# A change to a kernel

A Trainium2 kernel in Tile for eight cores. Each change is traced through the code before it is run; then its result is given, and at the end why.

## The inputs

From the reference program:

~~~python
kernel_name = 'mk_rec_standalone_d1_rec_40f637'
_drawn_inputs = setup_float32
def setup_float32(seed: int = 0):
    np.random.seed(seed)
    _w = jnp.asarray
    def _rec_inputs():
        import jax
        import jax.numpy as jnp
        _rk = jax.random.key(0)
        r_x = 7.22013e-05 + 1.00017 * jax.random.normal(jax.random.fold_in(_rk, 1), (4096, 512), jnp.float32)
        return r_x
    r_x = _rec_inputs()
    def _L0_rec_setup():
        import jax, jax.numpy as jnp
        import numpy as np
        IN, H1, H2, H3, H4, OUT = (512, 2048, 2048, 1024, 512, 1)
        key = jax.random.key(0)
        ks = jax.random.split(key, 12)
        def lin(k, fan_in, fan_out):
            bound = 1.0 / np.sqrt(fan_in)
            k1, k2 = jax.random.split(k)
            W = jax.random.uniform(k1, (fan_out, fan_in), jnp.float32, -bound, bound)
            b = jax.random.uniform(k2, (fan_out,), jnp.float32, -bound, bound)
            return (W, b)
        x = jax.random.normal(ks[0], (16384, IN), jnp.float32)
        cross_w = jnp.ones((IN,), jnp.float32)
        cross_b = jnp.zeros((IN,), jnp.float32)
        W1, b1 = lin(ks[1], IN, H1)
        W2, b2 = lin(ks[2], H1, H2)
        W3, b3 = lin(ks[3], H2, H3)
        W4, b4 = lin(ks[4], H3, H4)
        Wo, bo = lin(ks[5], H4, OUT)
        return {'x': x, 'cross_w': cross_w, 'cross_b': cross_b, 'W1': W1, 'b1': b1, 'W2': W2, 'b2': b2, 'W3': W3, 'b3': b3, 'W4': W4, 'b4': b4, 'Wo': Wo, 'bo': bo}
    _L0_rec_all = _L0_rec_setup()
    _L0_rec_in = {k: v for k, v in _L0_rec_all.items() if k in ('cross_w', 'cross_b', 'W1', 'b1', 'W2', 'b2', 'W3', 'b3', 'W4', 'b4', 'Wo', 'bo', )}
    del _L0_rec_all
    return {
        "r_x": r_x,
        "L0_rec_cross_w": _L0_rec_in["cross_w"],
        "L0_rec_cross_b": _L0_rec_in["cross_b"],
        "L0_rec_W1": _L0_rec_in["W1"],
        "L0_rec_b1": _L0_rec_in["b1"],
        "L0_rec_W2": _L0_rec_in["W2"],
        "L0_rec_b2": _L0_rec_in["b2"],
        "L0_rec_W3": _L0_rec_in["W3"],
        "L0_rec_b3": _L0_rec_in["b3"],
        "L0_rec_W4": _L0_rec_in["W4"],
        "L0_rec_b4": _L0_rec_in["b4"],
        "L0_rec_Wo": _L0_rec_in["Wo"],
        "L0_rec_bo": _L0_rec_in["bo"],
    }
def setup_float32(seed=0):
    import zlib
    import numpy as np
    out = dict(_drawn_inputs(seed))
    spreads = {'L0_rec_cross_w': (1.0, 0.2), 'L0_rec_cross_b': (0.0, 0.8)}
    factors = {'L0_rec_b1': 27.041, 'L0_rec_b2': 8.0, 'L0_rec_b3': 8.0, 'L0_rec_b4': 4.327}
    for name, (base, spread) in spreads.items():
        noise = np.random.default_rng([zlib.crc32(name.encode()), seed]).standard_normal(out[name].shape)
        drawn = base * np.exp(spread * noise) if base else spread * noise
        out[name] = jnp.asarray(drawn.astype(out[name].dtype))
    for name, factor in factors.items():
        out[name] = (out[name] * factor).astype(out[name].dtype)
    return out
def setup_inputs():
    return {k: jnp.asarray(v).astype(jnp.bfloat16) for k, v in setup_float32(0).items()}
~~~

## The kernel

This version passes the check below.

~~~python
from concourse import mybir
BF = mybir.dt.bfloat16
F32 = mybir.dt.float32
ACT = mybir.ActivationFunctionType
ALU = mybir.AluOpType
ET = mybir.EngineType
P = 128
T = 512
H = 256
def input_shard_spec():
    return {"r_x": (("core_a", "core_b", "hbm"), None)}
def kernel(tc, ins, outs):
    nc = tc.nc
    out = outs[0]
    x = ins["r_x"]
    W1, W2, W3, W4 = [ins["L0_rec_W%d" % i] for i in (1, 2, 3, 4)]
    with (
        tc.sbuf_pool(name="const", bufs=1) as cp,
        tc.sbuf_pool(name="raw", bufs=6) as rp,
        tc.sbuf_pool(name="sums", bufs=2) as sp,
        tc.sbuf_pool(name="first", bufs=4) as gp,
        tc.sbuf_pool(name="left", bufs=1) as lp,
        tc.sbuf_pool(name="right", bufs=2) as ip,
        tc.sbuf_pool(name="small", bufs=1) as qp,
        tc.sbuf_pool(name="tmp", bufs=2) as tp,
        tc.sbuf_pool(name="scl", bufs=4) as hp,
        tc.sbuf_pool(name="out", bufs=3) as yp,
        tc.psum_pool(name="ps", bufs=8) as pp,
        tc.manual_schedule(),
    ):
        def bank(dtype=F32, n=T, p=P):
            return pp.tile([p, n], dtype, name="ps", tag="ps")
        def four(t, o, n):
            return t[:, o : o + 4 * n].rearrange("p (k n) -> p k n", k=4)
        xh = ip.tile([P, 8 * T], BF, name="right12", tag="right12")
        xT = [four(xh, s * 4 * H, H) for s in (0, 1)]
        w1 = []
        wlow = rp.tile([P, 8 * T], BF, name="wlow", tag="raw")
        whigh = rp.tile([P, 8 * T], BF, name="whigh", tag="raw")
        def load_w1(r, n):
            t = four(whigh, 4 * (r - 1024), n) if n == T else four(wlow, 4 * r, n)
            nc.sync.dma_start_transpose(out=t, in_=W1[r : r + n, :])
            for m in range(n // P):
                w1.append(t[:, :, m * P : (m + 1) * P])
        nc.sync.dma_start_transpose(out=xT[0][:], in_=x[0:H, :])
        load_w1(0, 256)
        nc.sync.dma_start_transpose(out=xT[1][:], in_=x[H:T, :])
        load_w1(256, 256)
        load_w1(512, 256)
        load_w1(768, 256)
        load_w1(1024, 512)
        load_w1(1536, 512)
        raws = []
        for Wl, pairs in ((W2, 8), (W3, 4)):
            for i in range(pairs):
                t = rp.tile([P, 16, 2 * P], BF, name="raw", tag="raw")
                nc.sync.dma_start_transpose(out=t[:], in_=Wl[i * 256 : (i + 1) * 256, :])
                raws.append(t)
        w4 = rp.tile([P, 8, T], BF, name="w4", tag="raw")
        nc.sync.dma_start_transpose(out=w4[:], in_=W4[:, :])
        crow = cp.tile([8, P], BF, name="crow")
        nc.gpsimd.dma_start(out=crow[0:4, :], in_=ins["L0_rec_cross_w"][:].rearrange("(k p) -> k p", p=P))
        nc.gpsimd.dma_start(out=crow[4:8, :], in_=ins["L0_rec_cross_b"][:].rearrange("(k p) -> k p", p=P))
        ident = cp.tile([64, 64], BF, name="ident")
        nc.gpsimd.memset(ident[:], 1.0)
        nc.gpsimd.affine_select(
            out=ident[:], in_=ident[:], compare_op=ALU.is_equal, fill=0.0, base=0,
            pattern=[[-1, 64]], channel_multiplier=1,
        )
        prow = cp.tile([64, P], BF, name="prow")
        off = {}
        r = 0
        for n in ("b1", "b2", "b3", "b4", "Wo"):
            v = ins["L0_rec_" + n]
            src = v[:, :].flatten() if n == "Wo" else v[:]
            k = src.shape[0] // P
            nc.gpsimd.dma_start(out=prow[r : r + k, :], in_=src.rearrange("(k p) -> k p", p=P))
            off[n] = r
            r += k
        npar = r
        bo = cp.tile([1, 1], BF, name="bo")
        nc.gpsimd.dma_start(out=bo[:], in_=ins["L0_rec_bo"][:].unsqueeze(1))
        z = cp.tile([P, T], BF, name="z")
        nc.vector.memset(z[:], 0.0)
        warm = bank()
        for _ in range(6):
            nc.tensor.matmul(warm[:], lhsT=z[:, 0:P], rhs=z[:], start=True, stop=True)
        zf = cp.tile([P, 1], F32, name="zf")
        nc.scalar.activation(zf[:], z[:, 0:1], ACT.Relu)
        cps = bank(BF, 8)
        nc.tensor.transpose(cps[:], crow[:], ident[0:8, 0:8])
        cwb = cp.tile([P, 8], BF, name="cwb")
        nc.vector.tensor_copy(cwb[:], cps[:])
        cbb = cwb[:, 4:8]
        nc.tensor.matmul(warm[:, 0:H], lhsT=z[:, 0:P], rhs=z[:, 0:H], start=True, stop=True)
        cbf = cp.tile([P, 4], F32, name="cbf")
        nc.vector.tensor_copy(cbf[:], cps[:, 4:8])
        xl = ip.tile([P, 8 * T // 2], F32, name="right12", tag="right12")
        xw1 = xl[:, 0:T].rearrange("p (s t) -> p s t", s=2)
        l1t = xl[:, T : 3 * T]
        h0 = [four(xh, (2 + s) * 4 * H, H) for s in (0, 1)]
        def cross(s):
            xw = bank()
            for k in range(4):
                nc.tensor.matmul(xw[:, 0:H], lhsT=cwb[:, k : k + 1].to_broadcast([P, P]), rhs=xT[s][:, k, :], start=k == 0, stop=k == 3)
            return xw
        def widen(s, xw):
            nc.scalar.activation(xw1[:, s, :], xw[:, 0:H], ACT.Identity, bias=1.0)
        def scale(s, ks):
            for k in ks:
                t = hp.tile([P, H], F32, name="h0t", tag="h0t")
                nc.vector.tensor_tensor(out=t[:], in0=xw1[:, s, :], in1=xT[s][:, k, :], op=ALU.mult)
                if k:
                    nc.scalar.activation(h0[s][:, k, :], t[:], ACT.Identity, bias=cbf[:, k : k + 1])
                else:
                    nc.gpsimd.tensor_scalar(
                        out=h0[s][:, k, :], in0=t[:], scalar1=cbf[:, k : k + 1], scalar2=None, op0=ALU.add
                    )
        par = cp.tile([P, 64], F32, name="par")
        parb = cp.tile([P, 64], BF, name="parb")
        def params():
            pt = bank(BF, 64)
            nc.tensor.transpose(pt[:, :npar], prow[:npar, :], ident[:npar, :npar])
            nc.vector.tensor_copy(par[:, :npar], pt[:, :npar])
            return pt
        c1 = cp.tile([P, 2], F32, name="c1")
        def l1(j, s, rhs):
            ps = bank()
            for m in (0, 1):
                for k in range(4):
                    nc.tensor.matmul(
                        ps[:, m * H : (m + 1) * H], lhsT=w1[2 * j + m][:, k, :], rhs=rhs[s][:, k, :],
                        start=m == k == 0, stop=k == 3, skip_group_check=True,
                    )
            return ps
        def l1_bias():
            ps = bank(n=2)
            for m in (0, 1):
                for k in range(4):
                    nc.tensor.matmul(
                        ps[:, m : m + 1], lhsT=w1[m][:, k, :], rhs=cbb[:, k : k + 1], start=k == 0, stop=k == 3,
                        skip_group_check=True,
                    )
            return ps
        def l1_unscaled(ps, s):
            t = l1t[:, s * T : (s + 1) * T].rearrange("p (m t) -> p m t", m=2)
            nc.vector.tensor_tensor(
                out=t, in0=ps[:].rearrange("p (m t) -> p m t", m=2),
                in1=xw1[:, s : s + 1, :].to_broadcast([P, 2, H]), op=ALU.mult,
            )
            return t
        def half(h, m, c):
            return h[:, m // 2, 2 * c + m % 2, :]
        def l1_evac(src, j, s, bias):
            for m in (0, 1):
                nc.scalar.activation(
                    half(h1, 2 * j + m, s), src[:, m * H : (m + 1) * H], ACT.Relu,
                    bias=bias[:, m : m + 1],
                )
        def l1_b(j):
            b = off["b1"] + 2 * j
            return par[:, b : b + 2]
        FORMS = (
            (0, 0, 1, 1, ALU.add), (1, 0, 0, 0, ALU.subtract), (0, 0, 0, 1, ALU.add), (1, 0, 1, 1, ALU.add),
            (0, 1, 1, 1, ALU.subtract),
        )
        class Right:
            def __init__(self, h, d):
                self.h, self.d = h, d
                self.in12 = self.in5 = None
            def t13(self, j):
                nc.vector.tensor_tensor(
                    out=self.d[:, j, 0:2, :], in0=self.h[:, j, 2:4, :], in1=self.h[:, j, 0:3:2, :], op=ALU.subtract
                )
            def t2(self, j):
                nc.vector.tensor_tensor(
                    out=self.d[:, j, 2, :], in0=self.h[:, j, 3, :], in1=self.d[:, j, 0, :], op=ALU.subtract
                )
            def t4(self, j):
                nc.vector.tensor_tensor(
                    out=self.d[:, j, 3, :], in0=self.h[:, j, 1, :], in1=self.d[:, j, 2, :], op=ALU.subtract
                )
            def tops(self, j):
                return [(512, lambda: self.t13(j)), (256, lambda: self.t2(j)), (256, lambda: self.t4(j))]
            def tsum(self, j):
                for n, fn in self.tops(j):
                    fn()
            def ops12(self, k0, k1, lo, hi, eng):
                if self.in12 is None:
                    self.in12 = ip.tile([P, 8 * T], BF, name="right12", tag="right12")[:].rearrange(
                        "p (x k n t) -> p x k n t", x=2, k=4, n=4
                    )
                if k1 > k0 + 1:
                    o = self.in12[:, lo, k0:k1]
                    h = self.h[:, 2 * k0 : 2 * k1, lo, :].rearrange("p (k r) (c t) -> p k r c t", r=2, c=2)
                else:
                    o = self.in12[:, lo:hi, k0]
                    h = self.h[:, 2 * k0 : 2 * k1, lo:hi, :].rearrange("p r x (c t) -> p x r c t", c=2)
                return self.four(o, h, eng)
            def ops5(self, k0, k1, eng):
                if self.in5 is None:
                    self.in5 = ip.tile([P, 4 * T], BF, name="right5", tag="right5")[:].rearrange(
                        "p (k n t) -> p k n t", k=4, n=4
                    )
                d = self.d[:, 2 * k0 : 2 * k1, 0, :].rearrange("p (k r) (c t) -> p k r c t", r=2, c=2)
                return self.four(self.in5[:, k0:k1], d, eng)
            def inner12(self, *a):
                for n, fn in self.ops12(*a):
                    fn()
            def four(self, o, b, eng):
                n = o.shape[1] * P
                sub = lambda o, x, y: lambda: eng.tensor_tensor(out=o, in0=x, in1=y, op=ALU.subtract)
                return [
                    (2 * n, sub(o[:, :, 0:2, :], b[:, :, :, 1, :], b[:, :, 0, :, :])),
                    (n, sub(o[:, :, 2, :], b[:, :, 1, 1, :], o[:, :, 0, :])),
                    (n, sub(o[:, :, 3, :], b[:, :, 1, 0, :], o[:, :, 2, :])),
                ]
        h1 = cp.tile([P, 8, 4, H], BF, name="h1")
        da, db = [cp.tile([P, 8, 4, H], BF, name=n) for n in ("da", "db")]
        R1 = Right(h1, da)
        class WSums:
            def __init__(self, t):
                self.t, self.n = t, t.shape[1] // 2
                self.s = {}
                self.a = [[t[:, c::2, r * P : (r + 1) * P] for c in (0, 1)] for r in (0, 1)]
            def sum(self, n, eng):
                pool = gp if n == 1 else sp
                self.s[n] = pool.tile([P, 8, P], BF, name="s%d" % n, tag="s%d" % n)
                a, s = self.a, self.get
                i0, i1, op = {
                    1: lambda: (a[1][0], a[1][1], ALU.add), 2: lambda: (s(1), a[0][0], ALU.subtract),
                    3: lambda: (a[0][0], a[1][0], ALU.subtract), 4: lambda: (a[0][1], s(2), ALU.subtract),
                }[n]()
                eng.tensor_tensor(out=s(n), in0=i0, in1=i1, op=op)
            def get(self, n):
                return self.s[n][:, : self.n, :]
        class Left:
            def __init__(self, wa, wb, kind, tag=None):
                self.w, self.kind = (wa, wb), kind
                self.x = x = 2 if kind == 12 else 1
                tag = tag or ("left12" if kind == 12 else "left5")
                self.s = lp.tile([P, 4 * x * T], BF, name=tag, tag=tag)[:].rearrange(
                    "p (n k x m) -> p n k x m", n=4, k=4, x=x
                )
            def a(self, i, r):
                w = self.w[i]
                if self.kind == 5:
                    return w.get(1)[:, r::2, :].unsqueeze(2)
                return w.t[:, :, 0:P].rearrange("p (k r x) m -> p r k x m", r=2, x=2)[:, r, :, : self.x, :]
            def sum(self, n, eng):
                s, a = self.s, self.a
                i0, i1, op = {
                    1: lambda: (a(1, 0), a(1, 1), ALU.add), 2: lambda: (s[:, 0], a(0, 0), ALU.subtract),
                    3: lambda: (a(0, 0), a(1, 0), ALU.subtract), 4: lambda: (a(0, 1), s[:, 1], ALU.subtract),
                }[n]()
                eng.tensor_tensor(out=s[:, n - 1], in0=i0, in1=i1, op=op)
        COL, STEP, HOP = 0.000512, 0.068, 0.1
        def cost(n):
            return STEP + n * 0.00052
        class Flow:
            def __init__(self, ve):
                self.pe, self.ve, self.ae = 0.0, ve, 0.0
                self.jobs, self.outs, self.n = [], [], 0
            def job(self, key, n, fn, at=0.0, prio=0):
                self.chain(key, [(n, fn)], at, prio)
            def chain(self, key, ops, at=0.0, prio=0, n=None, after=()):
                if n is None:
                    self.n += 1
                    n = self.n
                self.jobs.append((prio, n, key, cost(ops[0][0]), at, ops, after))
                self.jobs.sort(key=lambda j: j[:2])
            def run(self, j):
                self.jobs.remove(j)
                prio, n, key, c, at, ops, after = j
                self.need(*after)
                ops[0][1]()
                self.ve = max(self.ve, at) + c
                if ops[1:]:
                    self.chain(key, ops[1:], self.ve + 0.13, prio, n)
            def need(self, *keys):
                while True:
                    todo = [j for j in self.jobs if j[2] in keys]
                    if not todo:
                        return
                    self.run(min(todo, key=lambda j: (j[4] > self.ve, j[0], j[1])))
            def fill(self, upto):
                while self.jobs:
                    ready = [j for j in self.jobs if j[4] <= self.ve and not any(i[2] in j[6] for i in self.jobs)]
                    if not ready:
                        at = min(j[4] for j in self.jobs if j[4] > self.ve)
                        if at >= upto:
                            return
                        self.ve = at
                        continue
                    if self.ve + ready[0][3] > upto + SLACK:
                        return
                    self.run(ready[0])
            def vec(self, r, n, out, in0, in1, op=ALU.add):
                self.fill(r)
                nc.vector.tensor_tensor(out=out, in0=in0, in1=in1, op=op)
                self.ve = max(self.ve, r) + cost(n)
            def copy(self, o, i, r=None):
                r = max(r or 0.0, self.pe) + HOP
                self.flush(r)
                nc.scalar.copy(o, i)
                n = i.shape[-1]
                self.ae = max(self.ae, r) + 0.05 + n * 0.00083
                return self.ae + HOP
            def out(self, r, fn, then=None):
                self.outs.append((r, fn, then))
                self.outs.sort(key=lambda o: o[0])
            def flush(self, r):
                while self.outs and max(self.ae, self.outs[0][0]) + 0.37 <= r + 0.05:
                    t, fn, then = self.outs.pop(0)
                    fn()
                    self.ae = max(self.ae, t) + 0.37
                    if then:
                        then(self.ae + HOP)
        SLACK = 0.15
        F = Flow(0.0)
        def f32t(name):
            return tp.tile([P, H], F32, name=name, tag=name)
        def small(name):
            return qp.tile([P, P], F32, name=name, tag=name)
        def matmuls(ps, lhs, rhs, ks, n, start):
            for k in ks:
                nc.tensor.matmul(
                    ps, lhsT=lhs(k), rhs=rhs(k), start=start and k == 0, stop=k == n - 1, skip_group_check=True
                )
                F.pe += rhs(k).shape[-1] * COL
        def inner(x, X, L, R, i):
            al, ar, bl, br = [X[p][:, q * P : (q + 1) * P] for p in "ab" for q in (0, 1)]
            lone = x == 2
            S = lambda n: lambda k: L.s[:, n - 1, k, i, :]
            A = lambda p, r: lambda k: L.a(p, r)[:, k, i, :]
            src = R.d[:, :, 0, :] if x == 5 else R.h[:, :, x - 1, :]
            B = lambda r, c: lambda k: src[:, 2 * k + r, c * P : (c + 1) * P]
            D = lambda n: lambda k: (R.in5 if x == 5 else R.in12[:, x - 1])[:, k, {1: 0, 3: 1, 2: 2, 4: 3}[n], :]
            f, u2 = [small("%s%d" % (n, x)) for n in ("f", "w")]
            mul = lambda ps, lhs, rhs, start=False: matmuls(ps, lhs, rhs, range(4), 4, start)
            pu = qp.tile([P, H], F32, name="u%d" % x, tag="u%d" % x)
            u1 = pu[:, P:H]
            mul(bl, A(0, 0), B(0, 0), lone)
            F.copy(pu[:, 0:P] if lone else al, bl)
            yield
            mul(ar, S(1), D(1))
            F.copy(f[:], ar)
            yield
            mul(bl, S(2), D(2))
            F.copy(u1, bl)
            yield
            mul(al, A(0, 1), B(1, 0))
            yield
            if not lone:
                mul(ar, S(4), B(1, 1))
                F.vec(F.pe + HOP, P, ar, u1, ar)
                yield
            mul(bl, S(3), D(3))
            t = F.copy(u2[:], bl)
            yield
            if lone:
                mul(ar, S(4), B(1, 1))
                yield
            mul(bl, A(1, 1), D(4))
            if lone:
                F.vec(F.pe + HOP, H, X["a"], pu[:], X["a"])
            F.vec(max(t, F.pe + HOP), P, br, u2[:], f[:])
            yield
        class Pair:
            def __init__(self, key, ws, R, hn, i, b0, X):
                self.key, self.ws, self.R, self.hn, self.i, self.X = key, ws, R, hn, i, X
                self.lo, self.hi = 2 * i, 2 * i + 1
                self.bl, self.bh = [par[:, b0 + m : b0 + m + 1] for m in (self.lo, self.hi)]
                self.t = {}
                self.at = {}
                self.start2 = True
            def mul(self, m, ps, start, ks=None):
                ws, h, d, t = self.ws, self.R.h, self.R.d, self.ws.t
                s = {3: 4, 5: 1, 6: 2, 7: 3}.get(m)
                F.need((self.key, s))
                lhs = {
                    1: lambda k: t[:, 2 * k, 0:P], 2: lambda k: t[:, 2 * k + 1, 0:P],
                    4: lambda k: t[:, 2 * k + 1, P : 2 * P],
                }.get(m, lambda k: ws.get(s)[:, k, :])
                rhs = {
                    1: lambda k: h[:, k, 0, :], 2: lambda k: h[:, k, 1, :], 3: lambda k: h[:, k, 3, :],
                    4: lambda k: d[:, k, 3, :], 5: lambda k: d[:, k, 0, :], 6: lambda k: d[:, k, 2, :],
                    7: lambda k: d[:, k, 1, :],
                }[m]
                matmuls(ps, lhs, rhs, ks or range(ws.n), ws.n, start)
            def out(self, r, c, src, t):
                def fn():
                    nc.scalar.activation(
                        half(self.hn, self.hi if r else self.lo, c), src, ACT.Relu,
                        bias=self.bh if r else self.bl,
                    )
                F.out(t, fn, lambda t: self.done(r, c, t))
            def done(self, r, c, t):
                pass
            def hold(self, n):
                self.t[n] = f32t("c%d" % n)
                self.at[n] = F.copy(self.t[n][:], self.X[1 if n > 5 else n], None)
            def add(self, r, c, n, src, t):
                y = yp.tile([P, H], F32, name="y", tag="y")
                F.vec(max(t, self.at[n]), H, y[:], self.t[n][:], src)
                self.out(r, c, y[:], F.ve + HOP + 0.3)
            def step(self, m, part=None):
                n = self.ws.n
                ks = {None: range(n), 0: range(n // 2), 1: range(n // 2, n)}[part]
                X = self.X[{1: 1, 5: 5, 2: 2, 6: 1, 3: 5, 7: 1, 4: 1}[m]]
                self.mul(m, X, m in (1, 5) or m == 2 and self.start2, ks)
                if part == 0:
                    return
                if m in (6, 7):
                    self.hold(m)
                if m == 3:
                    self.add(0, 1, 6, X, F.pe + HOP)
                if m == 7:
                    self.add(1, 1, 7, self.t[5][:], 0.0)
                if m == 4:
                    self.out(1, 0, X, F.pe + HOP)
        x0w = cross(0)
        widen(0, x0w)
        p00 = l1(0, 0, xT)
        x1w = cross(1)
        p01 = l1(0, 1, xT)
        scale(0, (0, 1))
        widen(1, x1w)
        scale(0, (2, 3))
        scale(1, (0,))
        pt = params()
        scale(1, (1, 2, 3))
        pb1 = l1_bias()
        b = off["b1"]
        nc.vector.tensor_tensor(out=c1[:], in0=pb1[:], in1=par[:, b : b + 2], op=ALU.add)
        nc.vector.tensor_copy(parb[:, :npar], pt[:, :npar])
        J = 3
        h2 = cp.tile([P, 8, 4, H], BF, name="h2")
        scratch = h2[:].rearrange("p j n t -> p (j n) t")
        lsum = scratch[:, 10:15, :].rearrange("p n (k m) -> p n k m", k=2)
        rsum = scratch[:, 0:10, :].rearrange("p (a k) t -> p a k t", k=2)
        la = [[w1[2 * J + r][:, c::2, :] for c in (0, 1)] for r in (0, 1)]
        for n in (3, 2, 0, 4, 1):
            f = FORMS[n]
            nc.gpsimd.tensor_tensor(out=lsum[:, n], in0=la[f[0]][f[1]], in1=la[f[2]][f[3]], op=f[4])
        def l1_rsums():
            for o, s0, k0, s1, k1, op in ((0, 0, 0, 1, 1, ALU.add), (1, 0, 1, 0, 0, ALU.subtract), (2, 1, 0, 1, 1, ALU.subtract)):
                nc.vector.tensor_tensor(out=rsum[:, o], in0=h0[s0][:, k0::2, :], in1=h0[s1][:, k1::2, :], op=op)
            nc.vector.tensor_tensor(
                out=scratch[:, 6:10, :], in0=h0[0][:], in1=h0[1][:], op=ALU.add
            )
        def l1_mul(n, ps, start):
            lhs, rhs = {
                1: (lsum[:, 0], rsum[:, 0]), 2: (lsum[:, 3], h0[0][:, 0::2, :]), 3: (la[0][0], rsum[:, 2]),
                4: (la[1][1], rsum[:, 1]), 5: (lsum[:, 2], h0[1][:, 1::2, :]),
                6: (lsum[:, 1], [rsum[:, 3, 0, :], rsum[:, 4, 0, :]]), 7: (lsum[:, 4], [rsum[:, 3, 1, :], rsum[:, 4, 1, :]]),
            }[n]
            for k in (0, 1):
                nc.tensor.matmul(
                    ps[:, 0:H], lhsT=lhs[:, k, :], rhs=rhs[k] if n > 5 else rhs[:, k, :],
                    start=start and k == 0, stop=k == 1, skip_group_check=True,
                )
        def l1_out(r, c, src):
            m = 2 * J + r
            b = off["b1"] + m
            nc.scalar.activation(half(h1, m, c), src, ACT.Relu, bias=par[:, b : b + 1])
        r0 = l1_unscaled(p00, 0)
        r1 = l1_unscaled(p01, 1)
        l1_evac(l1(1, 0, h0), 1, 0, l1_b(1))
        l1_evac(r0.rearrange("p m t -> p (m t)"), 0, 0, c1)
        l1_evac(l1(2, 0, h0), 2, 0, l1_b(2))
        l1_evac(r1.rearrange("p m t -> p (m t)"), 0, 1, c1)
        l1_rsums()
        e1, e2 = l1(1, 1, h0), l1(2, 1, h0)
        pb, pa, pc = bank(), bank(), bank()
        c, q, v = [hp.tile([P, H], F32, name=n, tag="h0t")[:] for n in ("lc", "lq", "lv")]
        l1_mul(2, pb, True)
        l1_mul(5, pa, True)
        l1_mul(1, pc, True)
        nc.scalar.copy(c, pb[:, 0:H])
        nc.vector.tensor_tensor(out=q, in0=c, in1=pa[:, 0:H], op=ALU.add)
        nc.vector.tensor_tensor(out=v, in0=pc[:, 0:H], in1=q, op=ALU.subtract)
        l1_evac(e1, 1, 1, l1_b(1))
        l1_evac(e2, 2, 1, l1_b(2))
        e = l1(4, 0, h0)
        l1_mul(4, pb, False)
        l1_mul(3, pa, False)
        l1_out(1, 0, pb[:, 0:H])
        l1_out(0, 1, pa[:, 0:H])
        l1_evac(e, 4, 0, l1_b(4))
        R1.tsum(0)
        R1.tsum(1)
        l1_evac(l1(4, 1, h0), 4, 1, l1_b(4))
        l1_mul(7, pb, False)
        l1_mul(6, pa, False)
        for r, ps in ((0, pb), (1, pa)):
            u = hp.tile([P, H], F32, name="lu", tag="h0t")
            nc.vector.tensor_tensor(out=u[:], in0=v, in1=ps[:, 0:H], op=ALU.add)
            l1_out(r, r, u[:])
        R1.tsum(2)
        R1.tsum(4)
        R1.tsum(3)
        W = [WSums(r) for r in raws] + [WSums(w4[:, :, 0 : 2 * P])]
        first = Left(W[0], W[1], 1, "left5")
        R1.inner12(0, 1, 0, 1, nc.gpsimd)
        R1.inner12(1, 2, 0, 1, nc.gpsimd)
        for j in range(5, 8):
            for c in (0, 1):
                l1_evac(l1(j, c, h0), j, c, l1_b(j))
                if j == 7 and c == 0:
                    R1.tsum(6)
            if j == 5:
                R1.tsum(j)
                R1.inner12(2, 3, 0, 1, nc.gpsimd)
                W[0].sum(1, nc.vector)
            if j == 6:
                W[0].sum(2, nc.vector)
        for n in (1, 3, 2, 4):
            first.sum(n, nc.gpsimd)
        R1.inner12(3, 4, 0, 1, nc.vector)
        R1.tsum(7)
        R2, R3 = Right(h2, db), Right(h1[:, 0:4], da)
        def wsum(w, n, prio=0, at=0.0):
            if w < 13:
                F.job((w, n), 1024 if w < 12 else 512, lambda: W[w].sum(n, nc.vector), max(at, F.pe), prio)
        for w, n in ((1, 1), (0, 4), (0, 3), (1, 2), (1, 4), (1, 3), (2, 1), (3, 1)):
            wsum(w, n, 0, 0.0 if w < 2 else 4.0 * w - 4.8)
        F.ve = 2.0
        F.chain(("i2", 0), R1.ops12(0, 4, 1, 2, nc.vector), 0.0, 1)
        F.chain(("i5", 0), R1.ops5(0, 4, nc.vector), 0.0, 1)
        ORDER = {
            0: "2a 2b 5a 1 5b0 1 5b1 1 1 c5a c5b 1 c1a 1 11a 1 c1b 6a 11b 6b 3a 7a 7b 3b 4a 4b",
            4: "1 5 1 5 1 5 1 5 1 5 1 5 c1a c5a 1 5 2 6a0 2 6a1 2 3a0 2 3a1 c1b c5b 2 6b0 2 6b1 2 11a 11b 7a 7b 3b 4a 4b",
        }
        USUAL = "1 5 2 1 5 2 1 5 2 1 5 2 1 5 2 1 5 2 c1a c5a 1 5 2 c1b c5b 11a 6a 11b 6b 3a 7a 7b 3b 4a 4b"
        def banks():
            x1, x5, y5, x2, y1 = [bank() for _ in range(5)]
            lo, hi = slice(0, H), slice(H, T)
            return {1: {"a": x1[:, lo], "b": y1[:, lo]}, 5: {"a": x5[:, lo], "b": y5[:, lo]}, 2: {"a": x2[:, lo], "b": x2[:, hi]}}
        def clear(n, p):
            q = P * (p == "a")
            F.copy(nx[n][p][:, q : q + P], z[:, 0:P])
        nx = banks()
        clear(1, "a")
        clear(1, "b")
        L12 = L5 = None
        for g in range(6):
            R, Rn, base, bn = (R1, R2, 0, "b2") if g < 4 else (R2, R3, 8, "b3")
            ws = 2 * g, 2 * g + 1
            X = nx
            pair = {
                p: Pair(w, W[w], R, Rn.h, w - base, off[bn], {n: X[n][p] for n in X}) for p, w in zip("ab", ws)
            }
            pair["b"].start2 = False
            def rights(q, Rn=Rn, last=g in (3, 5), deep=g < 4):
                j = q.i
                seen = []
                pr = -1 if last else 1
                def done(r, c, t):
                    seen.append((r, c))
                    k = j // 2
                    if set(seen) >= {(0, 0), (0, 1), (1, 1)} and (r, c) != (1, 0):
                        F.chain(("t", j), Rn.tops(j)[:2], t, pr)
                        if deep and j % 2:
                            F.chain(("i5", 1, k), Rn.ops5(k, k + 1, nc.vector), t, pr, after=(("t", j - 1), ("t", j)))
                    if deep and j % 2 and last and c == 0:
                        F.chain(("i%d" % (1 + r), 1, k), Rn.ops12(k, k + 1, r, r + 1, nc.vector), t, pr)
                    elif deep and j % 2 and set(seen) >= {(0, 0), (1, 0)} and c == 0:
                        F.chain(("i12", 1, k), Rn.ops12(k, k + 1, 0, 2, nc.vector), t, pr)
                    if len(seen) == 4:
                        F.chain(("t4", j), Rn.tops(j)[2:], t, pr, after=(("t", j),))
                q.done = done
            for q in pair.values():
                rights(q)
            chain = {}
            if g == 0:
                chain[1] = inner(1, X[1], first, R, 0)
            else:
                for x, L, i in ((1, L12, 0), (2, L12, 1), (5, L5, 0)):
                    chain[x] = inner(x, X[x], L, R, i)
            if g == 1:
                F.need(("i2", 0), ("i5", 0))
            if g == 4:
                F.flush(1e9)
                F.need(
                    *[(n, 1, k) for n in ("i1", "i2", "i12", "i5") for k in range(4)],
                    *[(n, k) for n in ("t", "t4") for k in range(8)]
                )
            if g < 5:
                a, b = W[2 * g + 2], W[2 * g + 3]
                n12, n5 = Left(a, b, 12), Left(a, b, 5)
            def lefts5():
                F.need((2 * g + 2, 1), (2 * g + 3, 1))
                for n in (1, 3, 2, 4):
                    n5.sum(n, nc.gpsimd)
            if 0 < g < 5:
                lefts5()
            if g == 0:
                for n in (1, 2, 4):
                    n12.sum(n, nc.gpsimd)
                F.job(("l12", 3), 1024, lambda n12=n12: n12.sum(3, nc.vector), 7.5)
                for n in (1, 2, 4, 3):
                    F.job(("l5", n), 512, lambda n=n, n5=n5: n5.sum(n, nc.vector), 7.5)
            if g == 1:
                F.need((2, 1), (3, 1), ("l12", 3), *[("l5", n) for n in (1, 2, 3, 4)])
            for w in (2 * g + 4, 2 * g + 5):
                wsum(w, 1, 0, F.pe + 4.0 * (w - 2 * g - 3) if g else 4.0 * w - 4.8)
            for o in ORDER.get(g, USUAL).split():
                if len(o) == 1:
                    next(chain[int(o)])
                elif o[0] == "c":
                    pair[o[2]].hold(int(o[1]))
                elif o[:2] == "11":
                    q = pair[o[2]]
                    q.add(0, 0, 1, q.X[2], F.pe + HOP)
                else:
                    m, q = int(o[0]), pair[o[1]]
                    q.step(m, int(o[2]) if len(o) > 2 else None)
                    if o == "3b" and g < 5:
                        nx = banks()
                        for n, p in ((1, "a"), (5, "a"), (1, "b"), (5, "b")):
                            clear(n, p)
                    s = {6: 2, 3: 4, 7: 3}.get(m)
                    if s and not o[2:] == "0":
                        wsum(q.key + 2, s)
            if 0 < g < 5:
                for n in (1, 3, 2, 4):
                    n12.sum(n, nc.gpsimd)
            L12, L5 = n12, n5
        F.flush(1e9)
        F.fill(1e9)
        h3 = R3.h
        def relu(o, i, m, eng):
            b = par[:, off["b4"] + m : off["b4"] + m + 1]
            if eng == 0:
                nc.scalar.activation(o, i, ACT.Relu, bias=b)
            else:
                nc.vector.tensor_scalar(out=o, in0=i, scalar1=b, scalar2=0.0, op0=ALU.add, op1=ALU.max)
        wo = off["Wo"]
        one = cp.tile([P, P], BF, name="one")
        nc.gpsimd.memset(one[:], 0.0)
        nc.gpsimd.memset(one[:, 0:1], 1.0)
        wo3 = cp.tile([P, P], BF, name="wo3")
        nc.gpsimd.memset(wo3[:], 0.0)
        nc.gpsimd.tensor_copy(wo3[:, 0:1], parb[:, wo + 3 : wo + 4])
        bof = cp.tile([1, 1], F32, name="bof")
        nc.gpsimd.tensor_copy(bof[:], bo[:])
        r4 = ip.tile([P, 2 * T], F32, name="right5", tag="right5")[:].rearrange("p (j n t) -> p j n t", j=1, n=4)
        r42 = lp.tile([P, 2 * T], F32, name="left5", tag="left5")
        zz = [[hp.tile([P, H], F32, name="zz%d%d" % (j, i), tag="h0t") for i in (0, 1)] for j in (0, 1)]
        z4 = cp.tile([P, T], BF, name="z4")
        l4 = bank()
        for k in range(8):
            nc.tensor.matmul(
                l4[:], lhsT=w4[:, k, 2 * P : 3 * P], rhs=h3[:, k // 2, k % 2 :: 2, :], start=k == 0, stop=k == 7
            )
        def early():
            relu(r42[:, 0:T], l4[:], 2, 0)
            for c in (0, 1):
                nc.vector.tensor_scalar(
                    out=zz[0][c][:], in0=r42[:, c * H : (c + 1) * H], scalar1=par[:, wo + 2 : wo + 3],
                    scalar2=None, op0=ALU.mult,
                )
        seen = [0, 0]
        def weigh(m, c):
            n = seen[c]
            seen[c] += 1
            nc.vector.scalar_tensor_tensor(
                out=z4[:, c * H : (c + 1) * H] if n else zz[1][c][:], in0=half(r4, m, c),
                scalar=par[:, wo + m : wo + m + 1], in1=zz[n][c][:], op0=ALU.mult, op1=ALU.add,
            )
        Q = H // 2
        pieces = [slice(0, H), slice(H, H + Q), slice(H + Q, T)]
        h4 = [cp.tile([P, sl.stop - sl.start], BF, name="h4_%d" % i) for i, sl in enumerate(pieces)]
        def block3(i):
            sl = pieces[i]
            n = sl.stop - sl.start
            ps = bank()
            lo = sl.start % H
            for k in range(8):
                nc.tensor.matmul(
                    ps[:, 0:n], lhsT=w4[:, k, 3 * P : 4 * P], rhs=half(h3, k, sl.start // H)[:, lo : lo + n], start=k == 0, stop=k == 7
                )
            relu(h4[i][:], ps[:, 0:n], 3, i // 2)
        early()
        X = {n: bank()[:, 0:H] for n in (1, 5, 2)}
        q = Pair(12, W[12], R3, r4, 0, off["b4"], X)
        q.step(1)
        q.hold(1)
        q.step(5)
        q.hold(5)
        q.step(2)
        q.add(0, 0, 1, X[2], 0.0)
        q.step(6)
        q.step(3)
        F.flush(1e9)
        weigh(0, 0)
        q.step(7)
        F.flush(1e9)
        weigh(0, 1)
        block3(1)
        q.step(4)
        F.flush(1e9)
        weigh(1, 1)
        weigh(1, 0)
        block3(0)
        block3(2)
        py = [bank() for _ in pieces]
        def out_z(i, first):
            sl = pieces[i]
            nc.tensor.matmul(
                py[i][:, 0 : sl.stop - sl.start], lhsT=one[:], rhs=z4[:, sl], start=first, stop=not first
            )
        def out_h(i, first):
            n = pieces[i].stop - pieces[i].start
            nc.tensor.matmul(py[i][:, 0:n], lhsT=wo3[:], rhs=h4[i][:], start=first, stop=not first)
        out_h(1, True)
        out_z(1, False)
        out_z(0, True)
        out_h(0, False)
        out_z(2, True)
        out_h(2, False)
        mine = cp.tile([1, T], BF, name="mine")
        for i in (1, 0, 2):
            sl = pieces[i]
            n = sl.stop - sl.start
            if i == 0:
                nc.scalar.activation(mine[:, sl], py[i][0:1, 0:n], ACT.Identity, bias=bof[:])
            else:
                nc.vector.tensor_scalar(out=mine[:, sl], in0=py[i][0:1, 0:n], scalar1=bof[:], scalar2=None, op0=ALU.add)
        every = cp.tile([1, 8, T], BF, name="every")
        with tc.collective(replica_groups=[list(range(8))], shared_outs=[every[:]], sems=1) as cc:
            (recv,) = cc.sems
            inc = cc.remote_dma_broadcast_einops(every[:], mine[:], remote_sem=recv, repeat="R p f -> S p R f")
            cc.wait_inc(recv, inc, acquire=[every[:]])
        nc.sync.dma_start(out=out[:, :].flatten().rearrange("(o t) -> o t", o=1), in_=every[:].rearrange("p r f -> p (r f)"))
~~~

## The check

Each version is built for the chip and then run in the instruction-level simulator with its race detector on. The run must end, and the outputs must be finite and agree with the reference within bounds. A version can fail by a data race, a semaphore race, a deadlock, NaN or inf, wrong values, a read of memory that it has not written, or a refusal by the build. The simulator fills memory that was never written with NaN and refuses most reads of bytes that still belong to an earlier tile. Tile gives a tile its slot at its first write; tiles of one tag take their slots in the order in which the code first writes them, while other ready work may be reordered; a deadlock over slots is found when the kernel is built.

## Change 1, to the kernel above

~~~diff
--- before.py
+++ after.py
@@ -515,7 +515,7 @@
                 W[0].sum(1, nc.vector)
             if j == 6:
                 W[0].sum(2, nc.vector)
-        for n in (1, 3, 2, 4):
+        for n in (1, 2, 4, 3):
             first.sum(n, nc.gpsimd)
         R1.inner12(3, 4, 0, 1, nc.vector)
         R1.tsum(7)
@@ -529,7 +529,7 @@
         F.chain(("i2", 0), R1.ops12(0, 4, 1, 2, nc.vector), 0.0, 1)
         F.chain(("i5", 0), R1.ops5(0, 4, nc.vector), 0.0, 1)
         ORDER = {
-            0: "2a 2b 5a 1 5b0 1 5b1 1 1 c5a c5b 1 c1a 1 11a 1 c1b 6a 11b 6b 3a 7a 7b 3b 4a 4b",
+            0: "2a 2b 5a 1 5b0 1 5b1 1 1 c5a c5b 1 1 c1a 11a c1b 6a 11b 6b 3a 7a 7b 3b 4a 4b",
             4: "1 5 1 5 1 5 1 5 1 5 1 5 c1a c5a 1 5 2 6a0 2 6a1 2 3a0 2 3a1 c1b c5b 2 6b0 2 6b1 2 11a 11b 7a 7b 3b 4a 4b",
         }
         USUAL = "1 5 2 1 5 2 1 5 2 1 5 2 1 5 2 1 5 2 c1a c5a 1 5 2 c1b c5b 11a 6a 11b 6b 3a 7a 7b 3b 4a 4b"
@@ -591,7 +591,7 @@
                 n12, n5 = Left(a, b, 12), Left(a, b, 5)
             def lefts5():
                 F.need((2 * g + 2, 1), (2 * g + 3, 1))
-                for n in (1, 3, 2, 4):
+                for n in (1, 2, 4, 3):
                     n5.sum(n, nc.gpsimd)
             if 0 < g < 5:
                 lefts5()
@@ -624,7 +624,7 @@
                     if s and not o[2:] == "0":
                         wsum(q.key + 2, s)
             if 0 < g < 5:
-                for n in (1, 3, 2, 4):
+                for n in (1, 2, 4, 3):
                     n12.sum(n, nc.gpsimd)
             L12, L5 = n12, n5
         F.flush(1e9)
~~~

### Trace

1. The diff, hunk by hunk.
 - Hunk 1: `first.sum` order goes from 1,3,2,4 to 1,2,4,3, on GpSimd, tile `left5`.
 - Hunk 2: the `ORDER[0]` string for g = 0 is rewritten around `c1a`, `11a`, `c1b`. It drives the generator `chain[1]`, the PSUM tiles under tag `ps`, and the holds `t[1]`.
 - Hunk 3: the same reordering for `n5.sum` in `lefts5`, tag `left5`.
 - Hunk 4: the same reordering for `n12.sum`, tag `left12`.

2. Hunk 1: does 1,2,4,3 respect the dependencies inside `Left.sum`? Sum 1 reads a(1,0) and a(1,1). Sum 2 reads `s[:, 0]`, which sum 1 wrote. Sum 4 reads `s[:, 1]`, which sum 2 wrote. Sum 3 reads only a(0,0) and a(1,0). Each writes its own slice `s[:, n - 1]`. For kind 1, `a` reads raw tiles already loaded. All four run on GpSimd over the same 128 partitions, and Tile orders the read-after-write pairs. This order is valid.

3. Hunks 3 and 4 use the same method. For kind 5, `a` calls `w.get(1)`, and `F.need((2 * g + 2, 1), (2 * g + 3, 1))` precedes the loop. For kind 12, `a` reads `w.t`. In both, sum 4 still follows sum 2 and sum 2 follows sum 1. No slice is read before its write.

4. Hunk 2, counting the lone "1" tokens. Before: one after `5a`, one after `5b0`, two after `5b1`, one after `c5b`, one after `c1a`, one after `11a`: 7. After: one after `5a`, one after `5b0`, two after `5b1`, two after `c5b`: 6. Each such token executes `next(chain[int(o)])`.

5. How many advances does `inner` need for x = 1, where `lone` is false?
 - First: `mul(bl, A(0, 0), B(0, 0), lone)` and the copy to `al`.
 - Second: `mul(ar, S(1), D(1))`, copy to `f`.
 - Third: `mul(bl, S(2), D(2))`, copy to `u1`.
 - Fourth: `mul(al, A(0, 1), B(1, 0))`.
 - Fifth: `mul(ar, S(4), B(1, 1))` and the vector add into `ar`.
 - Sixth: `mul(bl, S(3), D(3))`, copy to `u2`.
 - Seventh: `mul(bl, A(1, 1), D(4))` and `F.vec(max(t, F.pe + HOP), P, br, u2[:], f[:])`.

 Six advances stop at the yield after `u2`. The seventh body never runs; at g = 1 `chain = {}` discards the generator, and nothing raises.

6. Does anything else write `br`? `br` is `X["b"][:, P:2P]`, that is `y1[:, 128:256]` of the tile made by `banks()`. `clear(1, "b")` uses `q = P * (p == "a")` = 0, so it fills columns 0 to 127 only. The `bl` matmuls address columns 0 to 127. `pair["b"].step(6)` and `step(7)` do write the whole X[1]["b"], but `c1b` stands before `6b`. `5a`, `5b0`, `5b1` use X[5]; `2a`, `2b` use X[2]. In the printed lines the only write of `br` before `c1b` was the seventh body.

7. What reads it? `c1b` runs `pair["b"].hold(1)`, whose `F.copy(self.t[n][:], self.X[1 if n > 5 else n], None)` copies all 256 columns of X[1]["b"] on ScalarE. Columns 128 to 255 are therefore read with no write under this tile. Tag `ps` has 8 slots, and `warm`, `cps`, x0w, p00, x1w, p01, pt, pb1 alone make eight tiles before the l1 work asks for more, so `y1` takes a reused slot. Those bytes belong to an earlier tile, and the simulator refuses that read.

8. Would the kernel be right if the read were allowed? Columns 0 to 127 of X[1]["b"] also lack A(1,1)·D(4), so `t[1]` for pair b would be wrong and `11b` would pass it into h2. This lies behind the read.

9. Pair a, for completeness: `al` is finished by the fourth advance and `ar` by the fifth, so `c1a` after the sixth finds X[1]["a"] complete. `11a` then uses `t[1]` and X[2]["a"], complete since `2a`. No fault there.

10. Forecast: the three sum reorderings hold. The schedule string drops one of seven advances, so `c1b` reads `y1[:, 128:256]` unwritten on every schedule. That comes first, ahead of the wrong values of step 8.

Verdict before the run: it reads memory that it has not written, or goes out of bounds (chance of passing: 2 in 100).

### Result

The version read memory that it had not written, or went out of bounds.

~~~text
concourse.bass_interp.WorkerFailure: Worker process crashed during simulation: 1 (exit code 1), 2 (exit code 1), 3 (exit code 1), 4 (exit code 1), 5 (exit code 1), 6 (exit code 1), 7 (exit code 1), 8 (exit code 1)
Worker 1 raised RuntimeError: Attempt to read data for psum tensor ps_503 (id: 28) accessed memory that's potentially conflicting with
- ps_330 (line 32, id: 14)
(The other workers' errors are in this exception's `raised`, and on stderr.)
~~~

## Why change 1 failed

Another version passed the same check. Against the failing version:

~~~diff
--- before.py
+++ after.py
@@ -529,7 +529,7 @@
         F.chain(("i2", 0), R1.ops12(0, 4, 1, 2, nc.vector), 0.0, 1)
         F.chain(("i5", 0), R1.ops5(0, 4, nc.vector), 0.0, 1)
         ORDER = {
-            0: "2a 2b 5a 1 5b0 1 5b1 1 1 c5a c5b 1 1 c1a 11a c1b 6a 11b 6b 3a 7a 7b 3b 4a 4b",
+            0: "2a 2b 5a 1 5b0 1 5b1 1 1 c5a c5b 1 1 1 c1a 11a c1b 6a 11b 6b 3a 7a 7b 3b 4a 4b",
             4: "1 5 1 5 1 5 1 5 1 5 1 5 c1a c5a 1 5 2 6a0 2 6a1 2 3a0 2 3a1 c1b c5b 2 6b0 2 6b1 2 11a 11b 7a 7b 3b 4a 4b",
         }
         USUAL = "1 5 2 1 5 2 1 5 2 1 5 2 1 5 2 1 5 2 c1a c5a 1 5 2 c1b c5b 11a 6a 11b 6b 3a 7a 7b 3b 4a 4b"
~~~

The rewritten `ORDER[0]` advances `chain[1]` six times before `c1b`: after `5a`, `5b0`, `5b1` twice, and `c5b` twice. `inner` has seven bodies. The seventh is the one left out: `mul(bl, A(1, 1), D(4))`, then `F.vec(max(t, F.pe + HOP), P, br, u2[:], f[:])`. That vector add is the only writer of `br`, columns 128 to 255 of `y1`, before `c1b`: `clear(1, "b")` fills columns 0 to 127, and `6b` comes later. `c1b` then runs `hold(1)`, whose `F.copy` reads all 256 columns.

`pp` has eight slots, so `y1` sits in a bank used before, and the unwritten half still belongs to an earlier tile. The message reports such a read, `ps_503` against `ps_330`. Both come from `bank()`; that `ps_503` is `y1` and the reader is `c1b` is likely, since neither is named.

The repaired string has a third `1` after `c5b`, hence seven advances before `c1a`. This cures the fault: `br` is written, and the missing product enters `bl`. The rule is in the stated check: most reads of bytes still held by an earlier tile are refused, and this one was.

A chip would be harmed too (not run). The Trainium skill's PSUM page says nothing resets PSUM data, so leftover values and an unfinished `bl` would pass through `11b` into `h2`, and `6b` would accumulate on them.

The trace in hindsight. The forecast was right. Steps 4 to 7 decided it: six tokens recounted against seven bodies, `br` without another writer before `c1b`, and `hold(1)` reading all 256 columns. Eight earlier `ps` tiles in step 7 also recount correctly. The second fault, in step 8, is the absent `A(1, 1)` product in `bl`; the passing version has it back, because the same seventh body computes both. The three sum reorderings cleared in steps 2 and 3 stand in the passing version, so that pass supports them in the simulator. The result leaves unnamed which instruction read `ps_503`.

To carry over. When a schedule string that drives a generator is rewritten, count its advances against the generator's yields, and list which bytes the last body alone writes before the next full-width read of that PSUM tile.
